# A change to a kernel

A Trainium2 kernel in raw Bass. Each change is traced through the code before it is run; then its result is given, and at the end why.

## The inputs

From the reference program:

~~~python
kernel_name = 'mk_early_fusion_embed_d1_tok_img768_r4_8785c7'
~~~

The reference program's inputs, by name, type and shape:

~~~text
x: float32 [64, 3, 224, 224]
x_txt: int32 [64, 77]
L0_tok_W: float32 [192, 768]
L0_tok_b: float32 [192]
L0_tok_class_token: float32 [192]
L0_tok_pos_emb: float32 [197, 192]
L0_txt_emb: float32 [8000, 192]
L0_txt_Wq: float32 [64, 192]
L0_txt_bq: float32 [192]
L0_txt_Wk: float32 [64, 192]
L0_txt_bk: float32 [192]
L0_txt_Wv: float32 [64, 192]
L0_txt_bv: float32 [192]
L0_txt_Wf: float32 [192, 192]
L0_txt_bf: float32 [192]
L0_txt_g1: float32 [192]
L0_txt_b1: float32 [192]
L0_txt_g2: float32 [192]
L0_txt_b2: float32 [192]
L0_attn_Wq: float32 [192, 256]
L0_attn_Wk: float32 [192, 256]
L0_attn_Wv: float32 [192, 256]
L0_attn_Wo: float32 [256, 192]
L0_attn_Wg: float32 [192, 192]
L0_ffn_ln_w: float32 [192]
L0_ffn_w_router: float32 [192, 16]
L0_ffn_wi: float32 [16, 192, 768]
L0_ffn_wo: float32 [16, 768, 192]
~~~

## The kernel

This version passes the check below. Parts that the changes do not touch are left out, as marked.

~~~python
from contextlib import ExitStack
import numpy as np
import concourse.bass as bass
from concourse import mybir
F32 = mybir.dt.float32
I32 = mybir.dt.int32
BF16 = mybir.dt.bfloat16
ALU = mybir.AluOpType
ACT = mybir.ActivationFunctionType
AX = mybir.AxisListType
ds = bass.ds
BATCH = 64
TXT = 77
IMG = 196
SEQ = 1 + IMG + TXT
D = 192
# ... lines 17 to 25 left out
GATHERS = 4
# ... lines 27 to 29 left out
LN_EPS = 1e-5
C_OFF = (0, 99, 197)
C_LEN = (99, 98, 77)
CH = 99
NC_ = 3
PADT = C_OFF[2] + CH
KD = D // 96
AH, AD = 4, 64
DIM = AH * AD
AT0, AT1, AT2 = 0, SEQ, SEQ + (SEQ - C_OFF[1])
ATW = AT2 + C_LEN[2]
EXP = 16
CAP = 64
REGION = BATCH * CAP
TILE = 128
TILES = -(-BATCH * SEQ // TILE) + EXP
TABLE = EXP * REGION + TILE
NO_ROW = 1 << 20
ROW = 2 * D + 4
# ... lines 49 to 52 left out
        self.engine, self.sem, self.base, self.n = engine, sem, 0, 0
    def step(self, instruction):
        instruction.then_inc(self.sem, 1)
        self.n += 1
    def settle(self):
        self.engine.wait_ge(self.sem, self.base + self.n)
    def enter(self, offset):
        self.outer, self.base, self.n = (self.base + self.n, self.base + self.n + offset, 0)
# ... lines 61 to 63 left out
        self.base, self.n = self.start + per_turn * turns, 0
# ... lines 65 to 73 left out
def text_phase(nc, io, txt, ident, sems):
    with ExitStack() as ctx:
        S = Scope(nc, ctx, "t")
        S.sem = lambda name: sems.sem(f"t_{name}")
# ... lines 78 to 83 left out
        rows = S.sb("rows", [TXT, 2, GATHERS, D])
# ... lines 85 to 110 left out
        ps_qk = S.ps("qk", [128, 512])
# ... lines 112 to 121 left out
        staged, projected, k_made = S.sem("staged"), S.sem("projected"), S.sem("k_made")
# ... lines 123 to 130 left out
        dve_chain, passed_dve, passed_pool = S.sem("dve_chain"), S.sem("passed_dve"), S.sem("passed_pool")
# ... lines 132 to 149 left out
        def _(sp):
# ... lines 151 to 167 left out
            def turn(n, b, pair, quad, p4):
                if p4 % 2 == 0 and within(b, 2):
                    spread(pair + 1, (p4 // 2 + 1) % 2)
# ... lines 171 to 174 left out
        def _(pool):
# ... lines 176 to 178 left out
            with pool.Fori(0, BATCH // (2 * GATHERS)) as j:
                for par in range(2):
# ... lines 181 to 185 left out
                    for g in range(GATHERS):
                        pool.indirect_dma_start(
                            out=rows[:, par, g, :], out_offset=None, in_=io["emb"],
                            in_offset=bass.IndirectOffsetOnAxis(ap=ids_now[:, par, g:g + 1], axis=0),
# ... lines 190 to 197 left out
            def turn(n, b, pair, quad, p4):
                if p4 % 2 and within(b, 4):
                    pool.wait_ge(v_projected, n + 1)
                    pool.wait_ge(normed, 4 * n)
                    carry(pool, passed_pool)
                    stage(pair + 2, b + 3, p4 // 2)
                for r in range(4):
                    pool.wait_ge(inverted, 4 * n + r + 1)
                    pool.tensor_tensor(probs[0:TXT, p4 % 2, r, :, :], probs[0:TXT, p4 % 2, r, :, :],
                                       rinv[:, p4 % 2, r, :].unsqueeze(2).to_broadcast([TXT, 3, TXT]),
                                       ALU.mult).then_inc(normed, 1)
# ... lines 209 to 221 left out
        def _(act):
            act.wait_ge(loaded, 16 * LOADS)
            def turn(n, b, pair, quad, p4):
                par = p4 % 2
                for r in range(4):
                    if r == 2 and within(b, 2):
                        if par:
                            k_relu(pair + 1, (p4 // 2 + 1) % 2)
                        else:
                            act.wait_ge(q_in[p4 // 2], 64 * quad + 64)
                            q_relu(pair + 1)
                    act.wait_ge(topped, 4 * n + r + 1)
                    for c in range(3):
                        e = act.activation(probs[0:TXT, par, r, c, :], ps_s[0:TXT, r, c * TXT:(c + 1) * TXT], ACT.Exp,
                                           bias=top[:, r, c:c + 1], accum_out=rsum[:, par, r, c:c + 1])
                    e.then_inc(exp_done, 1)
# ... lines 238 to 273 left out
        def _(pe):
# ... lines 275 to 297 left out
            def turn_probs(n, p4):
                for r in range(4):
                    pe.wait_ge(normed, 4 * n + r + 1)
                    for c in range(3):
                        hh = 3 * (r % 2) + c
# ... lines 303 to 316 left out
            def turn(n, b, pair, quad, p4):
                pe.wait_ge(q_in[p4 // 2], 64 * quad + 64)
                pe.wait_ge(k_made, pair + 1)
                for r in range(3):
                    pe.wait_ge(exp_done, 4 * n + r + 1)
                    scores(n, p4, r)
                pe.wait_ge(exp_done, 4 * n + 4)
                pe.wait_ge(v_read, n + 1)
                if within(b, 1):
                    project_v(((p4 + 1) // 2) % 2, (p4 + 1) % 2)
                scores(n, p4, 3)
                if within(b, 2):
                    if p4 % 2:
                        pe.wait_ge(q_made, pair + 2)
                    project(pair + 1, (p4 // 2 + 1) % 2, p4 % 2)
                if p4 or not isinstance(b, int) or b:
                    turn_probs(n - 1, (p4 + 3) % 4)
                if p4 or not isinstance(b, int) or b:
                    mix(n - 1, (p4 + 3) % 4)
            with pe.Fori(0, LAYERS) as layer:
# ... lines 337 to 344 left out
                with pe.Fori(0, FSTEPS // 2) as j:
                    for par in range(2):
                        pe.wait_ge(t_ready, layer * FSTEPS + 2 * j + par + 1)
                        lo, hi = tb[:, par, 0, :], tb[0:D1, par, 1, :]
# ... lines 349 to 351 left out
                        pe.matmul(ps_s[0:D1, 2 + par, 0:FCOL], wf[0:D1, 1, D0:D], hi, start=False, stop=True).then_inc(f_ready, 1)
# ... lines 353 to 358 left out
        def _(dve):
# ... lines 360 to 372 left out
            dve.tensor_scalar(ids_ok[:], ids_wrapped[:], 0.0, float(VOCAB - 1), ALU.max, ALU.min).then_inc(ids_ready, 1)
# ... lines 374 to 377 left out
            with dve.Fori(0, BATCH // 2) as j:
                for par in range(2):
# ... lines 380 to 383 left out
                    dve.scalar_tensor_tensor(out=h[0:D1, 1, cols(b)], in0=ps_s[0:D1, par, TXT:2 * TXT], scalar=2.0,
                                             in1=pos[0:D1, 1, :], op0=ALU.mult, op1=ALU.add).then_inc(embedded, 1)
# ... lines 386 to 393 left out
            def turn(n, b, pair, quad, p4):
                for r in range(4):
                    dve.wait_ge(scored, 4 * n + r + 1)
                    if r == 2 and not (isinstance(b, int) and b < 2):
                        add_mixed(n - 2, b - 2)
                    if r == 3 and within(b, 1):
                        v_relu(n + 1, (p4 + 1) % 4)
                    dve.tensor_reduce(out=top[:, r, :], in_=ps_s[0:TXT, r, 0:3 * TXT].rearrange("p (c t) -> p c t", c=3),
                                      axis=AX.X, op=ALU.max, negate=True).then_inc(topped, 1)
                if p4 or not isinstance(b, int) or b:
                    copy_probs(n - 1)
                invert(n, p4 % 2, 0)
                invert(n, p4 % 2, 2)
            def invert(n, par, first):
                for r in range(first, first + 2):
                    dve.wait_ge(exp_done, 4 * n + r + 5)
                    dve.reciprocal(rinv[:, par, r, :], rsum[:, par, r, :]).then_inc(inverted, 1)
# ... lines 411 to 415 left out
            def add_mixed(n, b):
                dve.wait_ge(mixed, n + 1)
                dve.tensor_tensor(h[:, 0, cols(b)], h[:, 0, cols(b)], o_ps[:, 0, :], ALU.add)
                dve.tensor_tensor(h[0:D1, 1, cols(b)], h[0:D1, 1, cols(b)], o_ps[0:D1, 1, :], ALU.add).then_inc(added, 1)
                dve.wait_ge(added, n + 2)
                dve.bn_stats(out=stats[:, 0, ds(b, 1), :], in_=h[:, 0, cols(b)])
                dve.bn_stats(out=stats[0:D1, 1, ds(b, 1), :], in_=h[0:D1, 1, cols(b)]).then_inc(z_ready, 1)
            def affine(aff, count, which, n, ready):
# ... lines 424 to 426 left out
                dve.tensor_scalar(var_eps[:], mv[:, :, 1], BN_EPS, None, ALU.add).then_inc(var_ready, 1)
# ... lines 428 to 432 left out
                dve.tensor_tensor(aff[:, 1, :], vecs[:, which + 1, :], shift[:], ALU.subtract).then_inc(ready, 1)
            LAYER_CHAIN = FSTEPS + 6
            with dve.Fori(0, LAYERS) as layer:
                ch.enter(layer * LAYER_CHAIN)
                start, base = ch.start, ch.base
                n0 = layer * BATCH
                dve.wait_ge(aff2_ready, layer + 1)
                dve.tensor_scalar(h[0:D1, 1, :], h[0:D1, 1, :], aff2[0:D1, 0, 1:2], aff2[0:D1, 1, 1:2],
                                  ALU.mult, ALU.add).then_inc(base_high, 1)
# ... lines 442 to 447 left out
                dve.sem_inc(passed_dve, 1)
                affine(aff1, BATCH, 1, 2 * layer + 1, aff1_ready)
                done = ch.n
                with dve.Fori(0, FSTEPS // 2) as j:
                    for par in range(2):
# ... lines 453 to 461 left out
                        dve.bn_stats(out=stats[0:D1, 1, ds(q, 1), :], in_=h[0:D1, 1, ds(q * FCOL, FCOL)]).then_inc(u_ready, 1)
                ch.base, ch.n = base, done + FSTEPS
                dve.wait_ge(u_ready, (layer + 1) * FSTEPS + 2)
                dve.sem_inc(passed_dve, 1)
# ... lines 466 to 468 left out
            with dve.Fori(0, BATCH // 2) as j:
                for par in range(2):
                    b = 2 * j + par
                    dve.wait_ge(y_turned, b + 1)
                    dve.tensor_copy(txt[:, ds(b, 1), :], ps_s[0:TXT, par, 0:D]).then_inc(y_stored, 1)
def carry(engine, sem):
    engine.sem_inc(sem, 1)
def fusion_phase(nc, io, out, txt, ident, rows_dram, table_dram, run, sems):
    with ExitStack() as ctx:
        S = Scope(nc, ctx, "f")
        S.sem = lambda name: sems.sem(f"f_{name}")
        xk = S.sb("patches", [128, 2, KP, 2 * CH])
        wt = S.sb("w_tok", [128, KP, D])
        posb = S.sb("pos_bias", [CH, 2, D])
# ... lines 483 to 490 left out
        mask = S.sb("mask", [CH, ATW])
        tri = S.sb("tri", [CH, CH], BF16)
        ones = S.sb("ones", [CH, CH], BF16)
        rank = S.sb("rank", [CH, NC_, EXP])
        minus_half = S.sb("minus_half", [CH, NC_])
        pad_ids = S.sb("pad_ids", [128, TABLE // 128], I32)
        tid = S.sb("tid", [CH, NC_])
        tid_i = S.sb("tid_i", [CH, 2, NC_], I32)
        h = S.sb("h", [CH, 4, NC_, D])
        st1, st2 = S.sb("st1", [CH, NC_, 6]), S.sb("st2", [CH, NC_, 6])
        mv1, mv2 = S.sb("mv1", [CH, NC_, 2]), S.sb("mv2", [CH, NC_, 2])
        ve1, ve2 = S.sb("ve1", [CH, NC_]), S.sb("ve2", [CH, NC_])
# ... lines 503 to 506 left out
        e_sb = S.sb("e", [128, 4, SEQ])
        r_sb = S.sb("r", [128, 4, SEQ])
        qk = S.sb("qk", [128, 2, 4, PADT])
        va = S.sb("va", [128, 2, NC_, AH, AD + 1])
        th = S.sb("th", [CH, 2, NC_, D])
        at = S.sb("at", [128, AH, ATW])
# ... lines 513 to 517 left out
        rt = S.sb("rt", [CH, 2, NC_, ROW])
        nT = S.sb("nT", [128, KD, PADT])
        best = S.sb("best", [CH, NC_])
        eq, less, ex = (S.sb(n, [CH, NC_, EXP]) for n in ("eq", "less", "ex"))
        esum = S.sb("esum", [CH, NC_])
        ranked = S.sb("ranked", [CH, NC_, EXP])
        first = S.sb("first", [CH, NC_])
        hot = S.sb("hot", [CH, NC_, EXP], BF16)
        at_cum, at_run = S.sb("at_cum", [CH, NC_, EXP]), S.sb("at_run", [CH, NC_, EXP])
        prio, place, over = (S.sb(n, [CH, NC_]) for n in ("prio", "place", "over"))
        slot0 = S.sb("slot0", [CH, NC_])
        slot = S.sb("slot", [CH, 2, NC_], I32)
        ob = S.sb("ob", [CH, 2, NC_, D])
        B = [S.ps(f"bank{n}", [128, 512]) for n in range(8)]
# ... lines 532 to 534 left out
        slots_out = [S.sem("slots_out0"), S.sem("slots_out1")]
        (tok_done, h_ready, text_ready, var1, rstd1, ln1, xT_turned, xT_lo, xT_hi, qk_done, qk_read, fm,
         vg_done, vg_ready, at_done, masked, num_done, o_ready, oT_turned, oT_ready, oT_high, y_done, h2_ready,
         var2, rstd2, rms_ready, l_ready, normed, base_ready, nT_turned, nT_ready, lg_done, ex_in, ex_ready,
         rp_ready, hot_ready, cum_done, slots_ready, ob_ready, pool_chain, chain, passed_dve, passed_pool) = (S.sem(n) for n in (
             "tok_done", "h_ready", "text_ready", "var1", "rstd1", "ln1", "xT_turned", "xT_lo", "xT_hi", "qk_done",
             "qk_read", "fm", "vg_done", "vg_ready", "at_done", "masked", "num_done", "o_ready", "oT_turned", "oT_ready", "oT_high",
             "y_done", "h2_ready", "var2", "rstd2", "rms_ready", "l_ready", "normed", "base_ready", "nT_turned",
             "nT_ready", "lg_done", "ex_in", "ex_ready", "rp_ready", "hot_ready", "cum_done", "slots_ready", "ob_ready",
             "pool_chain", "chain", "passed_dve", "passed_pool"))
# ... lines 545 to 557 stand in the diff
        @block.sync
        def _(sp):
            sp.dma_start(wt[:], io["w_tok"]).then_inc(loaded, 16)
            sp.dma_start(posb[:], io["pos_emb"]).then_inc(loaded, 16)
            sp.dma_start(bias[:], io["tok_bias"]).then_inc(loaded, 16)
            for t, n in ((wq, "a_wq"), (wk, "a_wk"), (wv, "a_wv"), (wg, "a_wg")):
# ... lines 564 to 567 left out
            sp.dma_start(mask[:], io["mask"]).then_inc(loaded, 16)
            sp.dma_start(rank[:], io["rank"]).then_inc(loaded, 16)
            sp.wait_ge(made, MADE)
            sp.dma_start(table_dram.rearrange("(p n) o -> p (n o)", p=128), pad_ids[:]).then_inc(filled, 16)
            def load_patches(b, p2):
                sp.wait_ge(tok_done, b + 1)
                carry(sp, passed_sp)
                sp.dma_start(xk[:, p2, :, :].rearrange("p k t -> p (k t)"),
                             io["patches"][ds(b, 1), :, :].rearrange("b p n -> (b p) n")).then_inc(xk_in[p2], 16)
            def store_rows(b, q):
                sp.wait_ge(ob_ready, b + 1)
                carry(sp, passed_sp)
                for n in range(NC_):
                    rows = slice(0, C_LEN[n])
                    sp.dma_start(rows_v[ds(b, 1), C_OFF[n]:C_OFF[n] + C_LEN[n], :].rearrange("b t n -> (b t) n"),
                                 rt[rows, q, n, :]).then_inc(rows_out[q], 16)
                    sp.dma_start(out[ds(b, 1), C_OFF[n]:C_OFF[n] + C_LEN[n], :].rearrange("b t n -> (b t) n"),
                                 ob[rows, q, n, :]).then_inc(rows_out[q], 16)
# ... lines 586 to 599 left out
        def _(pool):
            pool.memset(pad_ids[:], NO_ROW).then_inc(made, 1)
# ... lines 602 to 605 left out
            pool.memset(va[:], 1.0).then_inc(made, 1)
            pool.memset(minus_half[:], -0.5).then_inc(made, 1)
            pool.memset(ones[:], 1.0).then_inc(made, 1)
            pool.iota(tid[:], [[CH, NC_]], base=0, channel_multiplier=1, allow_small_or_imprecise_dtypes=True).then_inc(made, 1)
            pool.wait_ge(made, MADE)
# ... lines 611 to 617 stand in the diff
                        pool.wait_ge(l_ready, i - 3)
                    pool.tensor_copy(h[0:TXT, p4, 2, :], txt[:, ds(i, 1), :].rearrange("p b n -> p (b n)")).then_inc(text_ready, 1)
                if c:
                    pool.wait_ge(var2, i - 2)
                    pool.tensor_tensor(rs2[:], ve2[:], minus_half[:], ALU.pow).then_inc(rstd2, 1)
                    pool.wait_ge(rstd2, i - 2)
                    ch.step(pool.tensor_tensor(ms1[:], mv2[:, :, 1], rs2[:], ALU.mult))
                    ch.settle()
                    ch.step(pool.tensor_tensor(ms2[:], ms1[:], rs2[:], ALU.mult))
                    ch.settle()
                    carry(pool, passed_pool)
                    ch.step(pool.tensor_scalar(ms3[:], ms2[:], 1e-6, None, ALU.add))
                    ch.settle()
                    pool.tensor_tensor(rms[:], ms3[:], minus_half[:], ALU.pow).then_inc(rms_ready, 1)
                if a:
                    pool.wait_ge(var1, i + 1)
                    pool.tensor_tensor(rs1[:], ve1[:], minus_half[:], ALU.pow).then_inc(rstd1, 1)
                if c:
                    q = 1 - p2
                    pool.wait_ge(normed, i - 2)
                    pool.tensor_tensor(rt[:, q, :, D:2 * D], h[:, (p4 + 1) % 4, :, :], ln2[:], ALU.add).then_inc(base_ready, 1)
                    pool.wait_ge(rp_ready, i - 2)
                    carry(pool, passed_pool)
                    for n in range(NC_):
                        mm = pool.tensor_scalar(ob[:, q, n, :], rt[:, q, n, 0:D], rt[:, q, n, 2 * D:2 * D + 1], None, ALU.mult)
# ... lines 643 to 649 stand in the diff
                        pool.indirect_dma_start(
                            out=table_dram, out_offset=bass.IndirectOffsetOnAxis(ap=slot[rows, q, n:n + 1], axis=0),
# ... lines 652 to 674 stand in the diff
                    for n in range(4):
                        act.wait_ge(qk_done, 4 * (i - 1) + n + 1)
                        act.wait_ge(fm, 4 * (i - 1) + n + 1)
                        act.activation(e_sb[:, n, :], B[3 + n][:, 0:SEQ], ACT.Exp)
                        act.activation(r_sb[:, n, :], B[3 + n][:, 0:SEQ], ACT.Relu).then_inc(qk_read, 1)
                if c:
                    act.wait_ge(nT_turned, i - 2)
                    act.activation(nT[0:96, 0, 0:SEQ], B[1][0:96, 0:SEQ], ACT.Copy)
                    act.activation(nT[0:96, 1, 0:SEQ], B[2][0:96, 0:SEQ], ACT.Copy).then_inc(nT_ready, 1)
                if b1:
                    act.wait_ge(vg_done, 4 * (i - 1) + 1)
                    act.activation(va[0:CH, q, 0:2, :, 0:AD], B[3][0:CH, :].rearrange("p (c h e) -> p c h e", c=2, h=AH), ACT.Copy)
                    act.wait_ge(vg_done, 4 * (i - 1) + 2)
                    act.activation(va[0:CH, q, 2, :, 0:AD], B[4][0:CH, 0:DIM].rearrange("p (h e) -> p h e", h=AH), ACT.Copy)
                    act.wait_ge(vg_done, 4 * (i - 1) + 3)
# ... lines 690 to 704 stand in the diff
            pe.wait_ge(loaded, 16 * LOADS)
            pe.wait_ge(made, MADE)
            pe.sem_inc(tok_done, 2)
            def tokens(i, p2):
                pe.wait_ge(h_ready, i + 1)
                pe.wait_ge(xk_in[p2], 16 * ((i - p2) // 2) + 16 if isinstance(i, int) else 8 * (i - p2) + 16)
# ... lines 711 to 714 left out
                mm.then_inc(tok_done, 1)
# ... lines 716 to 721 left out
            def attend(m, p2, projected):
                pe.wait_ge(fm, 4 * m + 8)
                for g in range(2):
                    for part in range(2):
                        for r in range(2):
                            n = 4 * g + 2 * part + r
                            bank = B[3 + n % 4]
                            if n >= 4:
                                pe.wait_ge(masked, 8 * m + n - 3)
                            elif projected:
                                pe.wait_ge(qk_read, 4 * (m + 1) + n + 1)
                            kh = qk[AD * r:AD * r + AD, p2, 2 + g, :]
                            qh = qk[AD * r:AD * r + AD, p2, g, :]
                            if part == 0:
                                mm = pe.matmul(bank[0:CH, 0:SEQ], kh[:, 0:CH], qh[:, 0:SEQ], start=True, stop=True)
                            else:
                                w1 = SEQ - C_OFF[1]
                                pe.matmul(bank[0:CH, 0:w1], kh[:, C_OFF[1]:C_OFF[1] + CH], qh[:, C_OFF[1]:SEQ], start=True, stop=True)
                                mm = pe.matmul(bank[0:CH, w1:w1 + C_LEN[2]], kh[:, C_OFF[2]:PADT], qh[:, C_OFF[2]:SEQ],
                                               start=True, stop=True)
                            mm.then_inc(at_done, 1)
            def queries_keys(m, p2, attended, finished):
                pe.wait_ge(xT_lo, m + 1)
                pe.wait_ge(xT_hi, m + 1)
                if finished:
                    pe.wait_ge(h2_ready, m - 1)
# ... lines 748 to 754 left out
            def values_gate(m, p2, attended):
                for n, (w, width, chunks) in enumerate(((wv, DIM, (0, 1)), (wv, DIM, (2,)), (wg, D, (0, 1)), (wg, D, (2,)))):
                    if attended:
                        pe.wait_ge(masked, 8 * (m - 1) + n + 5)
                    else:
                        pe.wait_ge(qk_read, 4 * m + n + 1)
# ... lines 761 to 765 left out
            def numerators(m, p2, projected):
                pe.wait_ge(masked, 8 * m + 8)
                if projected:
                    pe.wait_ge(vg_ready, m + 2)
                for n in range(NC_):
                    for hh in range(AH):
                        for jj in range(n + 1):
                            at0 = (AT0, AT1, AT2)[jj] + C_OFF[n] - C_OFF[jj]
                            mm = pe.matmul(B[3 + n][0:C_LEN[n], hh * (AD + 1):(hh + 1) * (AD + 1)],
                                           at[:, hh, at0:at0 + C_LEN[n]], va[:, p2, jj, hh, :],
                                           start=(jj == 0), stop=(jj == n))
                    mm.then_inc(num_done, 1)
            def counts(m):
                pe.wait_ge(hot_ready, m + 1)
                for n in range(NC_):
                    for jj in range(n + 1):
                        w = tri if jj == n else ones
                        pe.matmul(B[7][0:CH, n * EXP:(n + 1) * EXP], w[0:C_LEN[jj], :], hot[0:C_LEN[jj], jj, :],
                                  start=(jj == 0), stop=(jj == n))
                for jj in range(NC_):
# ... lines 786 to 805 stand in the diff
                    for n in range(NC_):
                        for k in range(KD):
# ... lines 808 to 815 stand in the diff
                if b2:
                    pe.wait_ge(o_ready, i - 1)
                    if a:
                        pe.wait_ge(xT_lo, i + 1)
                        pe.wait_ge(xT_hi, i + 1)
                    for k in range(2):
                        for n in range(NC_):
                            mm = pe.transpose(B[1 + k][:, C_OFF[n]:C_OFF[n] + C_LEN[n]],
# ... lines 824 to 831 stand in the diff
                    for n in range(NC_):
                        bank, col = (B[6], n * D) if n < 2 else (B[3], 0)
                        for k in range(2):
# ... lines 835 to 840 stand in the diff
            ch = Chain(dve, chain)
            dve.sem_inc(h_ready, 1)
            dve.sem_inc(fm, 4)
            dve.sem_inc(slots_ready, 1)
            dve.wait_ge(loaded, 16 * LOADS)
            dve.wait_ge(made, MADE)
            ch.step(dve.tensor_tensor(posb[:], posb[:], bias[:], ALU.add))
            ch.step(dve.tensor_copy(tri[:], mask[:, 0:CH]))
            ch.step(dve.tensor_scalar(run[:], rank[:, 0, :], -float(REGION), float(REGION * EXP - 1), ALU.mult, ALU.add))
            ch.settle()
            ch.step(dve.tensor_scalar(tid[:, 2:3], tid[:, 2:3], float(C_OFF[2] - 2 * CH - 0), None, ALU.add))
# ... lines 852 to 861 stand in the diff
                        mm = dve.bn_stats(out=st2[:, n, :], in_=h[:, hc, n, :])
                    ch.step(mm)
                    ch.settle()
                    carry(dve, passed_dve)
                    for n in range(NC_):
                        mm = dve.bn_aggr(out=mv2[:, n, :], in_=st2[:, n, :])
# ... lines 868 to 873 stand in the diff
                        dve.wait_ge(base_ready, i - 3)
# ... lines 875 to 880 stand in the diff
                        dve.wait_ge(rows_out[q2], 48 * (i - 3 - (1 - p2)) if not isinstance(i, int) else 96 * ((i - 3) // 2))
                    for n in range(NC_):
# ... lines 883 to 915 stand in the diff
                        dve.wait_ge(xT_turned, i)
# ... lines 917 to 940 stand in the diff
                        num = B[3 + n][0:C_LEN[n], 0:AH * (AD + 1)].rearrange("p (h e) -> p h e", h=AH)
                        ch.step(dve.tensor_scalar(den[0:C_LEN[n], n, :], num[:, :, AD], 1e-6, None, ALU.max))
                        ch.settle()
                        ch.step(dve.reciprocal(rden[0:C_LEN[n], n, :], den[0:C_LEN[n], n, :]))
                        ch.settle()
                        mm = dve.tensor_tensor(o[0:C_LEN[n], n, :, :], num[:, :, 0:AD],
                                               rden[0:C_LEN[n], n, :].unsqueeze(2).to_broadcast([C_LEN[n], AH, AD]), ALU.mult)
                    mm.then_inc(o_ready, 1)
                if a:
                    dve.wait_ge(xT_turned, i + 1)
                    dve.tensor_copy(xT[0:96, p2, 1, 0:SEQ], B[2][0:96, 0:SEQ]).then_inc(xT_hi, 1)
                if b2:
# ... lines 953 to 976 stand in the diff
                                             in1=B[6][0:CH, 0:2 * D].rearrange("p (c n) -> p c n", c=2), op0=ALU.add, op1=ALU.mult)
                    ch.step(dve.scalar_tensor_tensor(out=gated[:, 2, :], in0=th[:, p2, 2, :], scalar=1.0, in1=B[3][0:CH, 0:D],
                                                     op0=ALU.add, op1=ALU.mult))
                    ch.settle()
# ... lines 981 to 997 stand in the diff
        S = Scope(nc, ctx, "m")
        S.sem = lambda name: sems.sem(f"m_{name}")
        wi0 = S.sb("wi0", [128, EXP, F])
        wir = S.sb("wir", [128, EXP, F // 2])
        wo = S.sb("wo", [128, EXP, FC, D])
# ... lines 1003 to 1008 left out
        rank = S.sb("rank", [1, EXP])
# ... lines 1010 to 1018 left out
        g = S.sb("rows", [TILE, N3, ROW])
# ... lines 1020 to 1039 left out
        def _(sp):
            sp.dma_start(below[:], io["below"]).then_inc(small, 16)
            sp.dma_start(tnum[:], io["tnum"]).then_inc(small, 16)
            sp.dma_start(rank[:], io["rank"][0:1, 0, :]).then_inc(small, 16)
# ... lines 1044 to 1047 left out
            def load_ids(j, p):
# ... lines 1049 to 1052 left out
                sp.dma_start(idt[:, p:p + 1], table_dram[ds(off, TILE), :]).then_inc(ids_in[p], 16)
# ... lines 1054 to 1059 left out
        def _(pool):
# ... lines 1061 to 1063 left out
            def gather(t, j, p):
# ... lines 1065 to 1070 left out
                pool.indirect_dma_start(
                    out=g[:, p, :], out_offset=None, in_=rows_dram,
                    in_offset=bass.IndirectOffsetOnAxis(ap=ids_g[:, p:p + 1], axis=0),
                    bounds_check=BATCH * SEQ - 1, oob_is_err=False).then_inc(rows_in[p], 16)
            def scatter(t, j, p):
# ... lines 1076 to 1082 left out
                pool.indirect_dma_start(
                    out=out.rearrange("b t n -> (b t) n"), out_offset=bass.IndirectOffsetOnAxis(ap=ids_s[:, p:p + 1], axis=0),
                    in_=ob[:, p, :], in_offset=None,
                    bounds_check=BATCH * SEQ - 1, oob_is_err=False).then_inc(rows_out[p], 16)
# ... lines 1087 to 1101 left out
        def _(act):
# ... lines 1103 to 1106 left out
            def hT(t):
                act.wait_ge(h_turned, t + 1)
                act.activation(hidT[:, 0:3, :], ps_t[0][:, 0:FH].rearrange("p (f t) -> p f t", f=3), ACT.Copy).then_inc(hT_lo, 1)
            def x_copy(t):
# ... lines 1111 to 1113 left out
                act.activation(xr[D1:128, 1, :], ps_x[0:D1, TILE:2 * TILE], ACT.Copy).then_inc(x_ready, 1)
# ... lines 1115 to 1179 left out
        def _(dve):
# ... lines 1181 to 1221 left out
            def finish(t, j, p):
# ... lines 1223 to 1225 left out
                dve.scalar_tensor_tensor(out=ob[:, p, :], in0=ps_y[:, 0:D], scalar=g[:, p, 2 * D:2 * D + 1], in1=g[:, p, D:2 * D],
                                         op0=ALU.mult, op1=ALU.add).then_inc(y_ready, 1)
# ... lines 1228 to 1246 left out
def build(nc, io, out):
    with ExitStack() as ctx:
        S = Scope(nc, ctx, "g")
        rows_dram = nc.dram_tensor("token_rows", [BATCH * SEQ, ROW], F32, kind="Internal").ap()
        table_dram = nc.dram_tensor("expert_table", [TABLE, 1], I32, kind="Internal").ap()
        ident = S.sb("ident", [128, 128])
        run = S.sb("run", [CH, EXP])
# ... lines 1254 to 1262 left out
        with ExitStack() as texts:
            txt = Scope(nc, texts, "g").sb("txt", [TXT, BATCH, D])
# ... lines 1265 to 1335 left out
~~~

## The check

Each version is built for the chip and then run in the instruction-level simulator with its race detector on. The run must end, and the outputs must be finite and agree with the reference within bounds. A version can fail by a data race, a semaphore race, a deadlock, NaN or inf, wrong values, a read of memory that it has not written, or a refusal by the build. The simulator fills memory that was never written with NaN and refuses most reads of bytes that still belong to an earlier tile. The race detector takes semaphore waits and drains, with what follows from them, as order. Queue order serves between TensorE's matmuls and transposes, except in the row-tile case below; on another engine it does not order a compute instruction's write after an earlier compute instruction's read, whatever the distance. It also counts as data races, when nothing orders them, two engines on one PSUM bank and 32-partition quadrant, reads included; two matmuls from different row tiles of one tiling mode into one bank and quadrant; and two Pool instructions in which different Q7 cores both read or both write the same 16 partitions, the cores being counted from each operand's start partition. A wait on an engine's compute instruction covers its earlier compute instructions. Most reads of SBUF or PSUM bytes last written under another tensor's name are refused, padding included.

## Change 1, to the kernel above

~~~diff
--- before.py
+++ after.py
@@ -545,13 +545,13 @@
         LOADS = 12
         MADE = 14
         def turns(engine, turn):
-            for i in range(4):
-                turn(i, i, i >= 0, i >= 1, i >= 2, i >= 3)
-            with engine.Fori(0, BATCH // 4 - 1) as j:
+            for i in range(8):
+                turn(i, i % 4, True, i >= 1, i >= 2, i >= 3, i >= 4)
+            with engine.Fori(0, BATCH // 4 - 2) as j:
                 for k in range(4):
-                    turn(4 * j + 4 + k, k, True, True, True, True)
-            for i in range(BATCH, BATCH + 3):
-                turn(i, i % 4, False, i - 1 < BATCH, i - 2 < BATCH, True)
+                    turn(4 * j + 8 + k, k, True, True, True, True, True)
+            for i in range(BATCH, BATCH + 4):
+                turn(i, i % 4, False, i - 1 < BATCH, i - 2 < BATCH, i - 3 < BATCH, True)
         passed_sp = S.sem("passed_sp")
         block = ctx.enter_context(nc.Block())
         rows_v = rows_dram.rearrange("(b t) n -> b t n", t=SEQ)
@@ -611,7 +611,7 @@
             pool.wait_ge(loaded, 16 * LOADS)
             pool.wait_ge(filled, 16)
             ch = Chain(pool, pool_chain)
-            def turn(i, p4, a, b1, b2, c):
+            def turn(i, p4, a, b1, b2, c, d):
                 p2 = p4 % 2
                 if a:
                     if not isinstance(i, int) or i >= 4:
@@ -643,7 +643,9 @@
                     ch.step(mm)
                     ch.settle()
                     pool.tensor_tensor(ob[:, q, :, :], ob[:, q, :, :], rt[:, q, :, D:2 * D], ALU.add).then_inc(ob_ready, 1)
-                    pool.wait_ge(slots_ready, i - 1)
+                if d:
+                    q = p2
+                    pool.wait_ge(slots_ready, i - 2)
                     carry(pool, passed_pool)
                     for n in range(NC_):
                         rows = slice(0, C_LEN[n])
@@ -652,23 +654,23 @@
                             in_=tid_i[rows, q, n:n + 1], in_offset=None,
                             bounds_check=EXP * REGION - 1, oob_is_err=False).then_inc(slots_out[q], 16)
             PER = 4
-            for i in range(4):
-                turn(i, i, i >= 0, i >= 1, i >= 2, i >= 3)
+            for i in range(8):
+                turn(i, i % 4, True, i >= 1, i >= 2, i >= 3, i >= 4)
             done = ch.n
-            with pool.Fori(0, BATCH // 4 - 1) as j:
+            with pool.Fori(0, BATCH // 4 - 2) as j:
                 for k in range(4):
                     ch.base, ch.n = done + (4 * j + k) * PER, 0
-                    turn(4 * j + 4 + k, k, True, True, True, True)
+                    turn(4 * j + 8 + k, k, True, True, True, True, True)
                     assert ch.n == PER, ch.n
-            ch.base, ch.n = done + (BATCH - 4) * PER, 0
-            for i in range(BATCH, BATCH + 3):
-                turn(i, i % 4, False, i - 1 < BATCH, i - 2 < BATCH, True)
+            ch.base, ch.n = done + (BATCH - 8) * PER, 0
+            for i in range(BATCH, BATCH + 4):
+                turn(i, i % 4, False, i - 1 < BATCH, i - 2 < BATCH, i - 3 < BATCH, True)
             for q in range(2):
                 pool.wait_ge(slots_out[q], 16 * NC_ * (BATCH // 2))
         @block.scalar
         def _(act):
             act.wait_ge(made, MADE)
-            def turn(i, p4, a, b1, b2, c):
+            def turn(i, p4, a, b1, b2, c, d):
                 p2 = p4 % 2
                 if b1:
                     q = 1 - p2
@@ -690,15 +692,15 @@
                     act.activation(th[:, q, 0:2, :], B[5][0:CH, 0:2 * D].rearrange("p (c n) -> p c n", c=2), ACT.Tanh, scale=0.5)
                     act.wait_ge(vg_done, 4 * (i - 1) + 4)
                     act.activation(th[:, q, 2, :], B[6][0:CH, 0:D], ACT.Tanh, scale=0.5).then_inc(vg_ready, 1)
-                if c:
-                    act.wait_ge(ex_in, i - 2)
-                    act.activation(ex[:], less[:], ACT.Exp).then_inc(ex_ready, 1)
                 if a:
                     act.wait_ge(xT_turned, i + 1)
                     act.activation(xT[0:96, p2, 0, 0:SEQ], B[1][0:96, 0:SEQ], ACT.Copy).then_inc(xT_lo, 1)
                 if b2:
                     act.wait_ge(oT_turned, i - 1)
                     act.activation(oT[:, 0, 0:SEQ], B[1][:, 0:SEQ], ACT.Copy).then_inc(oT_ready, 1)
+                if c:
+                    act.wait_ge(ex_in, i - 2)
+                    act.activation(ex[:], less[:], ACT.Exp).then_inc(ex_ready, 1)
             turns(act, turn)
         @block.tensor
         def _(pe):
@@ -786,20 +788,22 @@
                     mm = pe.matmul(B[7][0:CH, NC_ * EXP:(NC_ + 1) * EXP], ones[0:C_LEN[jj], :], hot[0:C_LEN[jj], jj, :],
                                    start=(jj == 0), stop=(jj == NC_ - 1))
                 mm.then_inc(cum_done, 1)
-            def turn(i, p4, a, b1, b2, c):
+            def turn(i, p4, a, b1, b2, c, d):
                 p2 = p4 % 2
                 q2 = 1 - p2
                 if a:
                     tokens(i, p2)
                 if b1:
                     queries_keys(i - 1, q2, attended=b2, finished=c)
+                if b2:
+                    attend(i - 2, p2, projected=b1)
                 if c:
                     pe.wait_ge(normed, i - 2)
                     turned(rt[:, q2, :, :]).then_inc(nT_turned, 1)
-                if b2:
-                    attend(i - 2, p2, projected=b1)
                 if b1:
                     values_gate(i - 1, q2, attended=b2)
+                if b2:
+                    numerators(i - 2, p2, projected=b1)
                 if c:
                     pe.wait_ge(nT_ready, i - 2)
                     pe.wait_ge(slots_ready, i - 2)
@@ -808,8 +812,6 @@
                             mm = pe.matmul(B[7][0:CH, n * EXP:(n + 1) * EXP], nT[:, k, C_OFF[n]:C_OFF[n] + CH], wr[:, k, :],
                                            start=(k == 0), stop=(k == KD - 1))
                     mm.then_inc(lg_done, 1)
-                if b2:
-                    numerators(i - 2, p2, projected=b1)
                 if a:
                     pe.wait_ge(ln1, i + 1)
                     turned(ln).then_inc(xT_turned, 1)
@@ -824,8 +826,6 @@
                                               o[0:C_LEN[n], n, 2 * k:2 * k + 2, :].rearrange("p h e -> p (h e)"),
                                               ident[0:C_LEN[n], 0:C_LEN[n]])
                     mm.then_inc(oT_turned, 1)
-                if c:
-                    counts(i - 3)
                 if b2:
                     pe.wait_ge(oT_ready, i - 1)
                     pe.wait_ge(oT_high, i - 1)
@@ -835,6 +835,8 @@
                             mm = pe.matmul(bank[0:CH, col:col + D], oT[:, k, C_OFF[n]:C_OFF[n] + CH], wo[:, k, :],
                                            start=(k == 0), stop=(k == 1))
                     mm.then_inc(y_done, 1)
+                if c:
+                    counts(i - 3)
             turns(pe, turn)
         @block.vector
         def _(dve):
@@ -852,10 +854,16 @@
             ch.settle()
             ch.step(dve.tensor_scalar(tid[:], tid[:], -float(SEQ), None, ALU.add))
             ch.settle()
-            def turn(i, p4, a, b1, b2, c):
+            def turn(i, p4, a, b1, b2, c, d):
                 p2 = p4 % 2
                 q2 = 1 - p2
                 hc = (p4 + 1) % 4
+                def masks(first):
+                    for n in range(first, first + 4):
+                        hh, part = 2 * (n // 4) + n % 2, (n % 4) // 2
+                        dve.wait_ge(at_done, 8 * (i - 2) + n + 1)
+                        lo, hi = (AT0, AT1) if part == 0 else (AT1, ATW)
+                        dve.tensor_tensor(at[0:CH, hh, lo:hi], B[3 + n % 4][0:CH, 0:hi - lo], mask[:, lo:hi], ALU.mult).then_inc(masked, 1)
                 if c:
                     dve.wait_ge(h2_ready, i - 2)
                     for n in range(NC_):
@@ -868,6 +876,24 @@
                     ch.step(mm)
                     ch.settle()
                     dve.tensor_scalar(ve2[:], mv2[:, :, 1], LN_EPS, None, ALU.add).then_inc(var2, 1)
+                if a:
+                    if not isinstance(i, int) or i > 3:
+                        dve.wait_ge(base_ready, i - 3)
+                    dve.wait_ge(tok_done, i + 3)
+                    dve.tensor_tensor(h[:, p4, 0:2, :], B[0][0:CH, 0:2 * D].rearrange("p (c n) -> p c n", c=2), posb[:],
+                                      ALU.add).then_inc(h_ready, 1)
+                    dve.wait_ge(h_ready, i + 2)
+                    dve.wait_ge(text_ready, i + 1)
+                    for n in range(NC_):
+                        mm = dve.bn_stats(out=st1[:, n, :], in_=h[:, p4, n, :])
+                    ch.step(mm)
+                    ch.settle()
+                    carry(dve, passed_dve)
+                    for n in range(NC_):
+                        mm = dve.bn_aggr(out=mv1[:, n, :], in_=st1[:, n, :])
+                    ch.step(mm)
+                    ch.settle()
+                    dve.tensor_scalar(ve1[:], mv1[:, :, 1], LN_EPS, None, ALU.add).then_inc(var1, 1)
                 if c:
                     dve.wait_ge(rstd2, i - 2)
                     if not isinstance(i, int) or i > 3:
@@ -875,6 +901,14 @@
                     for n in range(NC_):
                         mm = dve.tensor_scalar(ln2[:, n, :], h[:, hc, n, :], mv2[:, n, 0:1], rs2[:, n:n + 1], ALU.subtract, ALU.mult)
                     mm.then_inc(l_ready, 1)
+                if b1:
+                    for n in range(4):
+                        dve.wait_ge(qk_read, 4 * (i - 1) + n + 1)
+                        dve.scalar_tensor_tensor(out=qk[:, q2, n, 0:SEQ], in0=e_sb[:, n, :], scalar=1.0, in1=r_sb[:, n, :],
+                                                 op0=ALU.min, op1=ALU.add).then_inc(fm, 1)
+                if b2:
+                    masks(0)
+                if c:
                     dve.wait_ge(l_ready, i - 2)
                     dve.wait_ge(rms_ready, i - 2)
                     if not isinstance(i, int) or i >= 5:
@@ -883,33 +917,28 @@
                         mm = dve.scalar_tensor_tensor(out=rt[:, q2, n, 0:D], in0=ln2[:, n, :], scalar=rms[:, n:n + 1],
                                                       in1=lnw[:], op0=ALU.mult, op1=ALU.mult)
                     mm.then_inc(normed, 1)
-                if a:
-                    dve.wait_ge(tok_done, i + 3)
-                    dve.tensor_tensor(h[:, p4, 0:2, :], B[0][0:CH, 0:2 * D].rearrange("p (c n) -> p c n", c=2), posb[:],
-                                      ALU.add).then_inc(h_ready, 1)
-                    dve.wait_ge(h_ready, i + 2)
-                    dve.wait_ge(text_ready, i + 1)
-                    for n in range(NC_):
-                        mm = dve.bn_stats(out=st1[:, n, :], in_=h[:, p4, n, :])
-                    ch.step(mm)
-                    ch.settle()
-                    carry(dve, passed_dve)
-                    for n in range(NC_):
-                        mm = dve.bn_aggr(out=mv1[:, n, :], in_=st1[:, n, :])
-                    ch.step(mm)
-                    ch.settle()
-                    dve.tensor_scalar(ve1[:], mv1[:, :, 1], LN_EPS, None, ALU.add).then_inc(var1, 1)
-                if b1:
-                    for n in range(4):
-                        dve.wait_ge(qk_read, 4 * (i - 1) + n + 1)
-                        dve.scalar_tensor_tensor(out=qk[:, q2, n, 0:SEQ], in0=e_sb[:, n, :], scalar=1.0, in1=r_sb[:, n, :],
-                                                 op0=ALU.min, op1=ALU.add).then_inc(fm, 1)
                 if b2:
-                    for n in range(8):
-                        hh, part = 2 * (n // 4) + n % 2, (n % 4) // 2
-                        dve.wait_ge(at_done, 8 * (i - 2) + n + 1)
-                        lo, hi = (AT0, AT1) if part == 0 else (AT1, ATW)
-                        dve.tensor_tensor(at[0:CH, hh, lo:hi], B[3 + n % 4][0:CH, 0:hi - lo], mask[:, lo:hi], ALU.mult).then_inc(masked, 1)
+                    masks(4)
+                if d:
+                    wide = [CH, NC_, EXP]
+                    cum = B[7][0:CH, 0:NC_ * EXP].rearrange("p (c e) -> p c e", c=NC_)
+                    dve.wait_ge(cum_done, i - 3)
+                    dve.tensor_tensor(at_cum[:], cum, hot[:], ALU.mult)
+                    ch.step(dve.tensor_tensor(at_run[:], hot[:], run[:].unsqueeze(1).to_broadcast(wide), ALU.mult))
+                    ch.settle()
+                    dve.tensor_reduce(out=prio[:], in_=at_cum[:], axis=AX.X, op=ALU.add)
+                    ch.step(dve.tensor_reduce(out=place[:], in_=at_run[:], axis=AX.X, op=ALU.add))
+                    ch.step(dve.scalar_tensor_tensor(out=run[:], in0=B[7][0:CH, NC_ * EXP:(NC_ + 1) * EXP], scalar=float(CAP),
+                                                     in1=run[:], op0=ALU.min, op1=ALU.add))
+                    ch.step(dve.tensor_scalar(tid[:], tid[:], float(SEQ), None, ALU.add))
+                    ch.settle()
+                    dve.tensor_scalar(over[:], prio[:], CAP + 0.5, float(NO_ROW), ALU.is_gt, ALU.mult)
+                    ch.step(dve.tensor_tensor(slot0[:], prio[:], place[:], ALU.add))
+                    ch.settle()
+                    if not isinstance(i, int) or i >= 6:
+                        dve.wait_ge(slots_out[p2], 24 * (i - 4 - p2) if not isinstance(i, int) else 48 * ((i - 4) // 2))
+                    dve.tensor_copy(tid_i[:, p2, :], tid[:])
+                    dve.tensor_tensor(slot[:, p2, :], slot0[:], over[:], ALU.add).then_inc(slots_ready, 1)
                 if a:
                     dve.wait_ge(rstd1, i + 1)
                     if not isinstance(i, int) or i >= 1:
@@ -917,24 +946,6 @@
                     for n in range(NC_):
                         mm = dve.tensor_scalar(ln[:, n, :], h[:, p4, n, :], mv1[:, n, 0:1], rs1[:, n:n + 1], ALU.subtract, ALU.mult)
                     mm.then_inc(ln1, 1)
-                if c:
-                    lg = B[7][0:CH, 0:NC_ * EXP].rearrange("p (c e) -> p c e", c=NC_)
-                    wide = [CH, NC_, EXP]
-                    dve.wait_ge(lg_done, i - 2)
-                    ch.step(dve.tensor_reduce(out=best[:], in_=lg, axis=AX.X, op=ALU.max))
-                    ch.settle()
-                    dve.tensor_tensor(less[:], lg, best[:].unsqueeze(2).to_broadcast(wide), ALU.subtract).then_inc(ex_in, 1)
-                    ch.step(dve.tensor_tensor(eq[:], lg, best[:].unsqueeze(2).to_broadcast(wide), ALU.is_equal))
-                    ch.settle()
-                    ch.step(dve.tensor_tensor(ranked[:], eq[:], rank[:], ALU.mult))
-                    ch.settle()
-                    ch.step(dve.tensor_reduce(out=first[:], in_=ranked[:], axis=AX.X, op=ALU.max))
-                    ch.settle()
-                    dve.tensor_tensor(hot[:], rank[:], first[:].unsqueeze(2).to_broadcast(wide), ALU.is_equal).then_inc(hot_ready, 1)
-                    dve.wait_ge(ex_ready, i - 2)
-                    ch.step(dve.tensor_reduce(out=esum[:], in_=ex[:], axis=AX.X, op=ALU.add))
-                    ch.settle()
-                    dve.reciprocal(rt[:, q2, :, 2 * D:2 * D + 1].rearrange("p c o -> p (c o)"), esum[:]).then_inc(rp_ready, 1)
                 if b2:
                     for n in range(NC_):
                         dve.wait_ge(num_done, 3 * (i - 2) + n + 1)
@@ -953,24 +964,23 @@
                     dve.wait_ge(oT_turned, i - 1)
                     dve.tensor_copy(oT[:, 1, 0:SEQ], B[2][:, 0:SEQ]).then_inc(oT_high, 1)
                 if c:
-                    cum = B[7][0:CH, 0:NC_ * EXP].rearrange("p (c e) -> p c e", c=NC_)
-                    dve.wait_ge(cum_done, i - 2)
-                    dve.tensor_tensor(at_cum[:], cum, hot[:], ALU.mult)
-                    ch.step(dve.tensor_tensor(at_run[:], hot[:], run[:].unsqueeze(1).to_broadcast(wide), ALU.mult))
-                    ch.settle()
-                    dve.tensor_reduce(out=prio[:], in_=at_cum[:], axis=AX.X, op=ALU.add)
-                    ch.step(dve.tensor_reduce(out=place[:], in_=at_run[:], axis=AX.X, op=ALU.add))
-                    ch.step(dve.scalar_tensor_tensor(out=run[:], in0=B[7][0:CH, NC_ * EXP:(NC_ + 1) * EXP], scalar=float(CAP),
-                                                     in1=run[:], op0=ALU.min, op1=ALU.add))
-                    ch.step(dve.tensor_scalar(tid[:], tid[:], float(SEQ), None, ALU.add))
-                    ch.settle()
-                    dve.tensor_scalar(over[:], prio[:], CAP + 0.5, float(NO_ROW), ALU.is_gt, ALU.mult)
-                    ch.step(dve.tensor_tensor(slot0[:], prio[:], place[:], ALU.add))
-                    ch.settle()
-                    if not isinstance(i, int) or i >= 5:
-                        dve.wait_ge(slots_out[q2], 24 * (i - 3 - (1 - p2)) if not isinstance(i, int) else 48 * ((i - 3) // 2))
-                    dve.tensor_copy(tid_i[:, q2, :], tid[:])
-                    dve.tensor_tensor(slot[:, q2, :], slot0[:], over[:], ALU.add).then_inc(slots_ready, 1)
+                    lg = B[7][0:CH, 0:NC_ * EXP].rearrange("p (c e) -> p c e", c=NC_)
+                    wide = [CH, NC_, EXP]
+                    dve.wait_ge(lg_done, i - 2)
+                    ch.step(dve.tensor_reduce(out=best[:], in_=lg, axis=AX.X, op=ALU.max))
+                    ch.settle()
+                    dve.tensor_tensor(less[:], lg, best[:].unsqueeze(2).to_broadcast(wide), ALU.subtract).then_inc(ex_in, 1)
+                    ch.step(dve.tensor_tensor(eq[:], lg, best[:].unsqueeze(2).to_broadcast(wide), ALU.is_equal))
+                    ch.settle()
+                    ch.step(dve.tensor_tensor(ranked[:], eq[:], rank[:], ALU.mult))
+                    ch.settle()
+                    ch.step(dve.tensor_reduce(out=first[:], in_=ranked[:], axis=AX.X, op=ALU.max))
+                    ch.settle()
+                    dve.tensor_tensor(hot[:], rank[:], first[:].unsqueeze(2).to_broadcast(wide), ALU.is_equal).then_inc(hot_ready, 1)
+                    dve.wait_ge(ex_ready, i - 2)
+                    ch.step(dve.tensor_reduce(out=esum[:], in_=ex[:], axis=AX.X, op=ALU.add))
+                    ch.settle()
+                    dve.reciprocal(rt[:, q2, :, 2 * D:2 * D + 1].rearrange("p c o -> p (c o)"), esum[:]).then_inc(rp_ready, 1)
                 if b2:
                     dve.wait_ge(y_done, i - 1)
                     dve.scalar_tensor_tensor(out=gated[:, 0:2, :], in0=th[:, p2, 0:2, :], scalar=1.0,
@@ -981,17 +991,17 @@
                     dve.scalar_tensor_tensor(out=h[:, (p4 + 2) % 4, :, :], in0=gated[:], scalar=0.5, in1=h[:, (p4 + 2) % 4, :, :],
                                              op0=ALU.mult, op1=ALU.add).then_inc(h2_ready, 1)
             PER = 21
-            for i in range(4):
-                turn(i, i, i >= 0, i >= 1, i >= 2, i >= 3)
+            for i in range(8):
+                turn(i, i % 4, True, i >= 1, i >= 2, i >= 3, i >= 4)
             done = ch.n
-            with dve.Fori(0, BATCH // 4 - 1) as j:
+            with dve.Fori(0, BATCH // 4 - 2) as j:
                 for k in range(4):
                     ch.base, ch.n = done + (4 * j + k) * PER, 0
-                    turn(4 * j + 4 + k, k, True, True, True, True)
+                    turn(4 * j + 8 + k, k, True, True, True, True, True)
                     assert ch.n == PER, ch.n
-            ch.base, ch.n = done + (BATCH - 4) * PER, 0
-            for i in range(BATCH, BATCH + 3):
-                turn(i, i % 4, False, i - 1 < BATCH, i - 2 < BATCH, True)
+            ch.base, ch.n = done + (BATCH - 8) * PER, 0
+            for i in range(BATCH, BATCH + 4):
+                turn(i, i % 4, False, i - 1 < BATCH, i - 2 < BATCH, i - 3 < BATCH, True)
             ch.settle()
 def moe_phase(nc, io, out, ident, rows_dram, table_dram, run, sems):
     with ExitStack() as ctx:
~~~

### Trace

1. Hunks in diff order.
- `turns`: 8 unrolled turns, a loop of `BATCH // 4 - 2` = 14, tail i = 64..67, new flag `d`.
- Pool: the table scatter moves to `d`, with q = p2 and `slots_ready >= i - 2`.
- Pool loops: same bounds, PER 4.
- ACT: `ex` moves behind the `xT` and `oT` copies.
- PE: `attend` moves ahead of the `nT` transposes, `numerators` ahead of the logits, `counts` behind the y matmuls.
- DVE: masks split 4+4; the `a` block moves up with a `base_ready` wait; slot arithmetic goes to `d`; expert choice moves after `oT_high`; PER 21.

2. Trip counts. The loop gives i = 8..63. In the tail:
- i=64: a F, b1 T (63), b2 T, c T, d T.
- i=65: b1 is 64<64 = F, b2 T (63), c T (62), d T.
- i=66: c T (63), d T. i=67: only d (63).
Each stage thus runs 64 times. Chain base is done + 56*PER, matching 14*4 turns. DVE steps per turn: 2 (st2, mv2) + 2 (st1, mv1) + 5 (d) + 6 (den, rden) + 5 (best, eq, ranked, first, esum) + 1 (gated) = 21. Pool has 4. The asserts hold.

3. Are the `slots_ready` values right? It starts at 1, and the update for m = i-4 brings it to i-2, which the pool waits for. PE logits for m = i-3 wait `slots_ready >= i-2`, so the DVE has finished reading the counts of m-1 from B[7]. Closed.

4. `slots_out` reuse: at i=6, m=2, the wait is 48*((6-4)//2) = 48, the three scatters of m=0. At i=8 it is 24*4 = 96 (m=0,2); at i=9, 24*(9-4-1) = 96 (m=1,3). The final wait of 16*3*32 is reached at i=67. Values agree.

5. `rows_out`: i=5 waits 96 for m=0; i=7 waits 192 for m=0,2; i=8 (p2=0) waits 48*4 = 192 for m=1,3. Six DMAs of 16 per row set give 96 each. Right.

6. Moved `a` block on DVE: it writes `h[:, p4, 0:2]`, the slot of row i-4. The Pool reads that slot for the base in turn i-1, and the new `dve.wait_ge(base_ready, i - 3)` covers it. The DVE's own ln2 read was covered in turn i-1 by `dve.wait_ge(l_ready, ...)`. `ve1` is rewritten after `rstd1` was waited in turn i-1. `mv1` is rewritten after a settle later than the `ln` read. No gap here.

7. `hot` and B[7]: `hot` for m is written in turn m+3 and read by `counts(m)` and by the `d` block of turn m+4. That block waits `cum_done, i - 3` and settles before turn m+4 rewrites `hot`. `counts` overwrites the logit columns after `hot_ready`, behind the DVE's `less` and `eq` reads. Closed.

8. Can a middle turn deadlock? PE: tokens, queries, attend, nT, values, numerators, logits, xT, oT, y, counts. DVE masks(0) needs only the first four `at_done`; `attend` n=4 needs masked 8m+1. `normed` needs `rms_ready` and no PE nT work. masks(4) follows, so `values_gate` gets masked 8(m-1)+5 and up. `d` waits the previous turn's `cum_done`. ACT takes nT, then va/th, then xT, oT, ex, in the order PE and DVE produce them. `hot_ready` needs `lg_done`, issued before y; `y_done` is issued before `counts` waits. No cycle appears.

9. B[1]/B[2]: the nT transposes overwrite oT data, and PE waited `oT_ready` and `oT_high` before y of the previous turn. The xT transposes follow the `nT_ready` wait in turns that have c. oT waits `xT_lo` and `xT_hi` under a; at i=64, 65 `nT_ready` covers the bank instead. Ordered.

10. B[3] and B[6]: y writes chunk 2 to B[3] and chunks 0 and 1 to B[6]; the DVE reads both late in the turn, in the `gated` instructions, and then increments `h2_ready`. The next PE writer is `queries_keys` in a middle turn, which has `if finished: pe.wait_ge(h2_ready, m - 1)`. With m = i-1 that is i-2, the update of turn i-1. Does every turn have this wait before its first write?

11. At i=65, b1 is false, so `queries_keys` is skipped, and a is false, so there is no `tokens`. The first PE work is `attend(63, 1, projected=False)`. Its waits are `pe.wait_ge(fm, 4 * m + 8)` = 260; for n < 4, `elif projected` is false, so there is nothing else. `fm` starts at 4, and its 256th DVE increment comes in turn 64's b1 block, far ahead of turn 64's `gated` reads.

12. Does an earlier PE wait cover it? PE in turn 64 ends with y (m=62), then `counts(61)`, waiting `hot_ready >= 62`. On the DVE in turn 64 that increment precedes the `ex_ready` wait, `esum`, the reciprocal, the `y_done` wait and only then the reads of `B[6][0:CH, 0:2 * D]` and `B[3][0:CH, 0:D]`. Its last wait therefore does not reach them. `queries_keys(63)` in turn 64 waited h2_ready >= 62, which is turn 63's update.

13. What ordered this before? The old PE turn put `pe.wait_ge(normed, i - 2)` ahead of `attend`. At i=65 that is normed >= 63, incremented by the DVE in turn 65 after `dve.wait_ge(h2_ready, i - 2)`, hence after turn 64's `gated`. The move puts the wait after `attend`. Now the matmul n=0 into B[3] (and n=3 into B[6]) is unordered with DVE reads of the same bank, quadrants and bytes. The Trainium skill's PSUM page says a TensorE write and a VectorE read in one bank and quadrant collide, without arbitration.

14. Turn 2 has no finished y before it, and turns 3..64 have b1 and the wait, so the exposure is at i=65 alone. At i=66 b2 is false.

15. Weighing: counts, chains and slots hold, and no cycle was found. The missing order at i=65 is there on every schedule by the wait graph; overwritten y values would come only as its result. The SP loop is left out, and the missing order at i=65 does not rest on it. Forecast: the race detector reports PE `attend(63)` against the DVE `gated` reads on B[3] or B[6].

Verdict before the run: it fails with a data race (chance of passing: 5 in 100).

### Result

The version failed with a data race.

~~~text
PsumBankConflict: PSUM bank conflict (core 0): DVE READ(f_bank6) and the earlier PE WRITE(f_bank6) both use PSUM bank 6, partitions 0-31, and nothing orders them: the earlier instruction is PE instruction #12268 and engine DVE is only synchronized with PE instructions through #12253.
Prior Instruction I-6148 :  PE Matmult out=[dt.float32@f_bank6_set+175:[[512, 99], [1, 77]]] in=[dt.float32@f_qk_set+152933:[[2368, 64], [1, 77]], dt.float32@f_qk_set+153525:[[2368, 64], [1, 99]]] start_tensor_calc=True stop_tensor_calc=True tile_size=(64, 128) tile_position=(64, 0)  update:S[g_f_at_done]++1
Current Instruction I-7917 : DVE TensorScalarPtr wait:S[g_f_y_done]>=63 out=[dt.float32@f_gated_set:[[576, 99], [1, 384]]] in=[dt.float32@f_th_set:[[1152, 99], [1, 384]], 1, dt.float32@f_bank6_set:[[512, 99], [1, 384]]] op0=AluOpType.add reverse0=False op1=AluOpType.mult reverse1=False apply_transpose=False is_tensor_scalar_addr=False is_scalar_tensor_tensor=True is_tensor_tensor_scan=False negate_second_output=False 
~~~

## Trying a fix

Steps 11 to 13 found it: the PE write is `attend(63)` at i=65, n=3 into `f_bank6`; the DVE read is turn 64's `gated`, waiting `y_done` >= 63. PE must wait for `h2_ready` >= 63 before its first bank write, where `queries_keys` is skipped.

~~~diff
--- before.py
+++ after.py
@@ -797,4 +797,6 @@
                     queries_keys(i - 1, q2, attended=b2, finished=c)
                 if b2:
+                    if not b1:
+                        pe.wait_ge(h2_ready, i - 2)
                     attend(i - 2, p2, projected=b1)
                 if c:
~~~

Only i=65 has b2 without b1, so the wait runs once, for 63. That increment follows turn 64's reads of B[6] and B[3], and needs only `y_done` 63, already issued by PE, and no later PE work. No deadlock arises. The 64th update waits for PE work after this wait, so it cannot race it. Turns 66 and 67 write no banks B[3] to B[6]. The unprinted remainder is the main risk. Chance of passing: 92 in 100.

The patched version passed the check.

The pass confirms that the missing wait was the one fault the check met, and it cures it; the patched version was not run on a chip. The wait sits at i=65 alone, so `attend` keeps its place ahead of the `nT` transposes in every turn, and no part of the change is given up. At i=65 `attend(63)` now starts only after turn 64's update of `h`.

## Why change 1 failed

The deciding rule comes from the Trainium skill's PSUM page: two engines on one bank and quadrant collide without arbitration. Before the change, PE's wait on `normed` ahead of `attend` protected these lines, because the DVE reaches that increment only past its own `h2_ready` wait. PE may write before or while the DVE reads y, in overlapping columns, so a chip could give wrong values as well (not run).

The trace in hindsight. The cause was reached before the run; steps 10 to 13 decided it. The message confirms the bank 6 branch. The pair in bank 3, n=0 against the chunk 2 read, had the same missing order but is not named by the message; the one wait covers both. Recounted and holding: 21 DVE steps, 4 Pool steps, base 56*PER, `slots_out` 48 and 96, `rows_out` 96 and 192. Step 10 rests partly on left-out lines of `queries_keys`, though its `h2_ready` wait is printed. The patched version's pass supports the closed doubts on slots, chains and cycles.

To carry over. When a block is moved ahead of a wait in a software pipeline, check each fill or drain turn where neighbouring stages are switched off: the wait that protects a shared buffer, here a PSUM bank, may sit only in the skipped stage or in the block now behind it.
